# A change to a kernel

A Trainium2 kernel in raw Bass. Each change is traced through the code before it is run; then its result is given, and at the end why.

## The inputs

The reference program's inputs, by name, type and shape:

~~~text
x: float32 [64, 64, 512]
cond_1024: float32 [64, 256]
L0_cond_W3: float32 [256, 512]
L0_cond_b3: float32 [512]
L0_cond_W2: float32 [512, 512]
L0_cond_b2: float32 [512]
L0_ffn_W_base: float32 [512, 512]
L0_ffn_b_base: float32 [512]
L0_ffn_A_s: float32 [512, 16]
L0_ffn_B_s: float32 [16, 512]
L0_ffn_A_r: float32 [6, 512, 16]
L0_ffn_B_r: float32 [6, 16, 512]
L0_ffn_W_router: float32 [512, 6]
L0_ffn_b_router: float32 [6]
~~~

## The kernel

This version passes the check below.

~~~python
import concourse.bass as bass
from concourse import mybir
from contextlib import ExitStack
def adaln_ffn(nc, x, cond, W3, b3, W2, b2, W_base, b_base, A_s, B_s, A_r, B_r, W_router, b_router, out):
    F32 = mybir.dt.float32
    F32R = mybir.dt.float32r
    ALU = mybir.AluOpType
    ACT = mybir.ActivationFunctionType
    AX = mybir.AxisListType
    P = 128
    B, N, D = x.shape
    Q = cond.shape[1]
    E, _, R = A_r.shape
    KC = D // P
    QC = Q // P
    TG = 512
    TT = TG // P
    BG = TG // N
    NG = B * N // TG
    S = 32
    NQ = P // S
    ONE = E
    SH = 16
    RO = 32
    WARM_LOAD, WARM_COPY, WARM_SPLIT = 12, 6, 3
    assert ONE < SH and SH + R <= RO and RO + E * R == P and TT == KC and NG % 2 == 0 and NG >= 4
    x_groups = x.rearrange("b n d -> (b n) d").rearrange("(g t p) d -> g p t d", t=TT, p=P)
    x_quarters = x.rearrange("b n d -> (b n) d").rearrange("(g b i) (q f) -> g q i b f", b=TG // S, i=S, q=NQ)
    out_groups = out.rearrange("b n d -> (b n) d").rearrange("(g t p) d -> g p t d", t=TT, p=P)
    ctx = ExitStack()
    with ctx:
        def sb(name, shape, dt=F32):
            return ctx.enter_context(nc.sbuf_tensor(name, shape, dt))
        def bank(name):
            return ctx.enter_context(nc.psum_tensor(name, [P, 512], F32))
        def sem(name):
            return ctx.enter_context(nc.semaphore(name))
        x_nat = [sb(f"x_nat{i}", [P, TT, D]) for i in range(2)]
        x_quart = [sb(f"x_quart{i}", [P, TG // S, KC * S]) for i in range(2)]
        xT = [sb(f"xT{i}", [P, TG]) for i in range(2)]
        out_nat = [sb(f"out_nat{i}", [P, TT, D]) for i in range(2)]
        vsum = [sb(f"vsum{i}", [P, BG]) for i in range(2)]
        x1_sum = sb("x1_sum", [P, KC, TG])
        x1_full = sb("x1_full", [P, KC, TG])
        x1_hi = [sb(f"x1_hi{i}", [P, KC, TG], F32R) for i in range(2)]
        x1_lo = [sb(f"x1_lo{i}", [P, KC, TG], F32R) for i in range(2)]
        y_full = [sb(f"y_full{i}", [P, TG]) for i in range(2)]
        y_hi = sb("y_hi", [P, KC, TG], F32R)
        y_lo = sb("y_lo", [P, KC, TG], F32R)
        h_sb = sb("h_sb", [P, TG])
        h_head = sb("h_head", [P, P])
        h_nat = sb("h_nat", [P, TT, S])
        gate_logits = h_nat[:, :, 0:E]
        hw_full = sb("hw_full", [P, TG])
        hw_hi = sb("hw_hi", [P, TG], F32R)
        hw_lo = sb("hw_lo", [P, TG], F32R)
        W2_f = sb("W2_f", [P, KC, D])
        Wb_f = sb("Wb_f", [P, KC, D])
        Wd_f = sb("Wd_f", [P, KC, P])
        Wu_f = sb("Wu_f", [P, D])
        W2_hi = sb("W2_hi", [P, KC, D], F32R)
        W2_lo = sb("W2_lo", [P, KC, D], F32R)
        Wb_hi = sb("Wb_hi", [P, KC, D], F32R)
        Wb_lo = sb("Wb_lo", [P, KC, D], F32R)
        Wd_hi = sb("Wd_hi", [P, KC, P], F32R)
        Wd_lo = sb("Wd_lo", [P, KC, P], F32R)
        Wu_hi = sb("Wu_hi", [P, D], F32R)
        Wu_lo = sb("Wu_lo", [P, D], F32R)
        idle = sb("idle", [P, 512], mybir.dt.bfloat16)
        W3_sb = sb("W3_sb", [P, QC, D])
        cond_sb = sb("cond_sb", [B, Q])
        condT = sb("condT", [P, QC, B])
        qT = sb("qT", [P, KC, B])
        b3_sb = sb("b3_sb", [P, KC])
        b2_sb = sb("b2_sb", [P, KC])
        h_bias = sb("h_bias", [P, 1])
        ident = sb("ident", [P, P])
        earlier = sb("earlier", [P, E, E])
        lmax = sb("lmax", [P, TT])
        logit = sb("logit", [P, TT, E])
        diff = sb("diff", [P, TT, E, E])
        tie = sb("tie", [P, TT, E, E])
        beats = sb("beats", [P, TT, E, E])
        rank = sb("rank", [P, TT, E])
        expo = sb("expo", [P, TT, E])
        expo_top = sb("expo_top", [P, TT, E])
        den = sb("den", [P, TT])
        rden = sb("rden", [P, TT])
        w_nat = sb("w_nat", [P, TT, E * R])
        gatesT = sb("gatesT", [P, TG])
        m2_ps = [bank(f"m2_ps{t}") for t in range(TT)]
        m1_ps = [bank(f"m1_ps{m}") for m in range(KC - 1)] + [m2_ps[2]]
        hT = bank("hT")
        q_ps = [hT, m2_ps[0], m2_ps[1], m2_ps[3]]
        x_loaded = [sem(f"x_loaded{i}") for i in range(2)]
        quart_loaded = [sem(f"quart_loaded{i}") for i in range(2)]
        stored = [sem(f"stored{i}") for i in range(2)]
        cond_loaded, W3_loaded, b3_loaded, b2_loaded = sem("cond_loaded"), sem("W3_loaded"), sem("b3_loaded"), sem("b2_loaded")
        W2_loaded = [sem(f"W2_loaded{c}") for c in range(KC)]
        Wb_loaded, Wd_loaded, Wu_loaded = sem("Wb_loaded"), sem("Wd_loaded"), sem("Wu_loaded")
        bias_loaded = sem("bias_loaded")
        idle_ready = sem("idle_ready")
        zeroed, ident_ready, const_ready = sem("zeroed"), sem("ident_ready"), sem("const_ready")
        bias_ready = sem("bias_ready")
        condT_done, condT_copied, q_done, qT_ready = sem("condT_done"), sem("condT_copied"), sem("q_done"), sem("qT_ready")
        W_hi_ready = sem("W_hi_ready")
        W2_lo_ready, Wb_lo_ready, Wd_lo_ready, Wu_lo_ready = sem("W2_lo_ready"), sem("Wb_lo_ready"), sem("Wd_lo_ready"), sem("Wu_lo_ready")
        xT_ready, vsum_ready, x1_sum_ready, x1_full_ready = sem("xT_ready"), sem("vsum_ready"), sem("x1_sum_ready"), sem("x1_full_ready")
        x1_hi_ready, x1_lo_ready = sem("x1_hi_ready"), sem("x1_lo_ready")
        m1_done, y_full_ready, y_hi_ready, y_lo_ready = sem("m1_done"), sem("y_full_ready"), sem("y_hi_ready"), sem("y_lo_ready")
        h_done, h_ready = sem("h_done"), sem("h_ready")
        h_head_ready, logit_ready, expo_ready, gate_step = sem("h_head_ready"), sem("logit_ready"), sem("expo_ready"), sem("gate_step")
        w_ready, wT_done = sem("w_ready"), sem("wT_done")
        hw_ready, hw_hi_ready, hw_lo_ready = sem("hw_ready"), sem("hw_hi_ready"), sem("hw_lo_ready")
        m2_done, out_ready = sem("m2_done"), sem("out_ready")
        GATE_STEPS = 9
        block = ctx.enter_context(nc.Block())
        def per_batch(ap):
            return ap.rearrange("p (b n) -> p b n", n=N)
        def nth(g, par, unit):
            return (g - par) * (unit // 2) + unit
        def steps(eng, step):
            for g in range(3):
                step(g, g % 2)
            with eng.Fori(0, (NG - 4) // 2) as pair:
                for half in range(2):
                    step(pair * 2 + (3 + half), (3 + half) % 2)
            step(NG - 1, (NG - 1) % 2)
        def place(g):
            return tuple(isinstance(g, int) and g == n for n in (0, 1, NG - 1))
        @block.sync
        def _(sp):
            def at(groups, g):
                if isinstance(g, int):
                    return groups[g]
                view = groups[bass.ds(g, 1)]
                return view.rearrange("a p t d -> (a p) t d") if len(view.shape) == 4 else \
                    view.rearrange("a q p t d -> (a q) p t d")
            def load_quarters(g, par):
                quarters = at(x_quarters, g)
                for q in range(NQ):
                    sp.dma_start(x_quart[par][q * S:(q + 1) * S, :, :], quarters[q]).then_inc(quart_loaded[par], 16)
            load_quarters(0, 0)
            sp.dma_start(cond_sb[:, :], cond).then_inc(cond_loaded, 16)
            sp.dma_start(W3_sb[:, :, :], W3.rearrange("(k p) d -> p k d", p=P)).then_inc(W3_loaded, 16)
            for c in range(KC):
                sp.dma_start(W2_f[:, c, :], W2.rearrange("(p c) n -> p c n", c=KC)[:, c, :]).then_inc(W2_loaded[c], 16)
            sp.dma_start(b2_sb[:, :], b2.rearrange("(k p) -> p k", p=P), allow_slow_non_contiguous=True).then_inc(b2_loaded, 16)
            sp.wait_ge(zeroed, 4)
            sp.dma_start(Wd_f[:, :, 0:E], W_router.rearrange("(k p) e -> p k e", p=P)).then_inc(Wd_loaded, 16)
            sp.dma_start(Wd_f[:, :, SH:SH + R], A_s.rearrange("(k p) r -> p k r", p=P)).then_inc(Wd_loaded, 16)
            for k in range(KC):
                sp.dma_start(Wd_f[:, k, RO:P].rearrange("p (e r) -> p e r", r=R),
                             A_r[:, k * P:(k + 1) * P, :].rearrange("e p r -> p e r")).then_inc(Wd_loaded, 16)
            sp.dma_start(Wb_f[:, :, :], W_base.rearrange("(k p) d -> p k d", p=P)).then_inc(Wb_loaded, 16)
            load_quarters(1, 1)
            sp.dma_start(Wu_f[ONE:ONE + 1, :], b_base.rearrange("(a d) -> a d", a=1)).then_inc(Wu_loaded, 16)
            sp.dma_start(Wu_f[SH:SH + R, :], B_s).then_inc(Wu_loaded, 16)
            sp.dma_start(Wu_f[RO:P, :], B_r.rearrange("e r d -> (e r) d")).then_inc(Wu_loaded, 16)
            sp.dma_start(x_nat[0][:, :, :], x_groups[0]).then_inc(x_loaded[0], 16)
            def store(g, par):
                for t in range(TT):
                    sp.wait_ge(out_ready, TT * g + t + 1)
                    sp.dma_start(at(out_groups, g)[:, t, :], out_nat[par][:, t, :]).then_inc(stored[par], 16)
            def step(g, par, first=False):
                if not (isinstance(g, int) and g + 2 >= NG):
                    sp.wait_ge(xT_ready, KC * g + KC)
                    load_quarters(g + 2, par)
                if not first:
                    store(g - 1, 1 - par)
                if not (isinstance(g, int) and g + 1 >= NG):
                    sp.dma_start(x_nat[1 - par][:, :, :], at(x_groups, g + 1)).then_inc(x_loaded[1 - par], 16)
            step(0, 0, first=True)
            with sp.Fori(0, (NG - 4) // 2) as pair:
                for half in range(2):
                    step(pair * 2 + (1 + half), (1 + half) % 2)
            for g in range(NG - 3, NG):
                step(g, g % 2)
            store(NG - 1, (NG - 1) % 2)
            for par in range(2):
                sp.wait_ge(stored[par], 16 * TT * (NG // 2))
        @block.gpsimd
        def _(pool):
            nc.gpsimd.memset(ident[:, :], 0.0).then_inc(zeroed, 1)
            nc.gpsimd.memset(earlier[:, :, :], 1.0).then_inc(zeroed, 1)
            nc.gpsimd.memset(Wd_f[:, :, :], 0.0).then_inc(zeroed, 1)
            nc.gpsimd.memset(Wu_f[:, :], 0.0).then_inc(zeroed, 1)
            pool.wait_ge(zeroed, 2)
            nc.gpsimd.affine_select(out=ident[:, :], in_=ident[:, :], compare_op=ALU.not_equal, fill=1.0,
                                    base=0, pattern=[[-1, P]], channel_multiplier=1).then_inc(ident_ready, 1)
            nc.gpsimd.affine_select(out=earlier[:, :, :], in_=earlier[:, :, :], compare_op=ALU.is_gt, fill=0.0,
                                    base=0, pattern=[[1, E], [-1, E]], channel_multiplier=0).then_inc(const_ready, 1)
            nc.gpsimd.memset(gatesT[0:RO, :], 1.0).then_inc(const_ready, 1)
            def scale(g, c):
                n = KC * g + c
                pool.wait_ge(x1_sum_ready, n + 1)
                if not (isinstance(g, int) and g == 0):
                    pool.wait_ge(x1_lo_ready, n + 1 - KC)
                nc.gpsimd.tensor_tensor(per_batch(x1_full[:, c, :]), per_batch(x1_sum[:, c, :]),
                                        qT[:, c, bass.ds(BG * g, BG)].unsqueeze(2).to_broadcast([P, BG, N]),
                                        ALU.mult).then_inc(x1_full_ready, 1)
            def W_rest(lo, full, hi, n, ready):
                pool.wait_ge(W_hi_ready, n)
                nc.gpsimd.tensor_tensor(lo, full, hi.bitcast(F32), ALU.subtract).then_inc(ready, 1)
            for c in range(KC):
                if c:
                    pool.wait_ge(qT_ready, c + 1)
                    scale(0, c)
                W_rest(W2_lo[:, c, :], W2_f[:, c, :], W2_hi[:, c, :], c + 1, W2_lo_ready)
            W_rest(Wd_lo[:, :, :], Wd_f[:, :, :], Wd_hi[:, :, :], KC + 1, Wd_lo_ready)
            for k in range(KC):
                W_rest(Wb_lo[:, k, :], Wb_f[:, k, :], Wb_hi[:, k, :], KC + 2 + k, Wb_lo_ready)
            scale(1, 0)
            scale(1, 1)
            W_rest(Wu_lo[:, :], Wu_f[:, :], Wu_hi[:, :], 2 * KC + 2, Wu_lo_ready)
            for c in range(2, KC):
                scale(1, c)
            with pool.Fori(2, NG) as g:
                for c in range(KC):
                    scale(g, c)
        @block.scalar
        def _(act):
            act.dma_start(b3_sb[:, :], b3.rearrange("(p c) -> p c", c=KC)).then_inc(b3_loaded, 16)
            act.wait_ge(ident_ready, 1)
            nc.scalar.activation(h_bias[:, :], ident[:, ONE:ONE + 1], ACT.Copy).then_inc(bias_ready, 1)
            act.wait_ge(bias_ready, 1)
            act.dma_start(h_bias[0:E, :], b_router.rearrange("(e a) -> e a", a=1)).then_inc(bias_loaded, 16)
            def x1_split(g, par, c):
                act.wait_ge(x1_full_ready, KC * g + c + 1)
                nc.scalar.activation(x1_hi[par][:, c, :], x1_full[:, c, :], ACT.Copy).then_inc(x1_hi_ready, 1)
            def relu(g, m, first):
                n = KC * g + m
                act.wait_ge(m1_done, n + 1)
                if not (first and m < 2):
                    act.wait_ge(y_lo_ready, n - 1)
                nc.scalar.activation(y_full[m % 2][:, :], m1_ps[m][:, :], ACT.Relu,
                                     bias=b2_sb[:, m:m + 1]).then_inc(y_full_ready, 1)
                nc.scalar.activation(y_hi[:, m, :], m1_ps[m][:, :], ACT.Relu,
                                     bias=b2_sb[:, m:m + 1]).then_inc(y_hi_ready, 1)
            act.wait_ge(condT_done, 1)
            nc.scalar.activation(condT[:, :, :], hT[:, 0:QC * B].rearrange("p (k b) -> p k b", b=B), ACT.Copy).then_inc(condT_copied, 1)
            act.wait_ge(b3_loaded, 16)
            for c in range(KC):
                act.wait_ge(q_done, c + 1)
                nc.scalar.activation(qT[:, c, :], q_ps[c][:, 0:B], ACT.Relu,
                                     bias=b3_sb[:, c:c + 1]).then_inc(qT_ready, 1)
                if c:
                    x1_split(0, 0, c - 1)
                act.wait_ge(W2_loaded[c], 16)
                nc.scalar.activation(W2_hi[:, c, :], W2_f[:, c, :], ACT.Copy).then_inc(W_hi_ready, 1)
            act.wait_ge(Wd_loaded, 16 * (2 + KC))
            nc.scalar.activation(Wd_hi[:, :, :], Wd_f[:, :, :], ACT.Copy).then_inc(W_hi_ready, 1)
            act.wait_ge(Wb_loaded, 16)
            for k in range(KC):
                if k == KC // 2:
                    x1_split(0, 0, KC - 1)
                nc.scalar.activation(Wb_hi[:, k, :], Wb_f[:, k, :], ACT.Copy).then_inc(W_hi_ready, 1)
            act.wait_ge(b2_loaded, 16)
            act.wait_ge(bias_loaded, 16)
            def step(g, par):
                first, second, last = place(g)
                def split(c):
                    if not last:
                        x1_split(g + 1, 1 - par, c)
                for m in range(KC):
                    relu(g, m, first)
                    if not first and m >= (2 if second else 1):
                        split(m - (2 if second else 1))
                if first:
                    act.wait_ge(Wu_loaded, 48)
                    nc.scalar.activation(Wu_hi[:, :], Wu_f[:, :], ACT.Copy).then_inc(W_hi_ready, 1)
                act.wait_ge(h_done, g + 1)
                if not first:
                    act.wait_ge(logit_ready, g)
                for q in range(NQ):
                    nc.scalar.activation(h_head[q * S:(q + 1) * S, :], hT[0:S, q * P:(q + 1) * P], ACT.Identity,
                                         bias=h_bias[0:S, 0:1]).then_inc(h_head_ready, 1)
                if not first:
                    act.wait_ge(hw_ready, g)
                nc.scalar.activation(h_sb[:, :], hT[:, :], ACT.Identity, bias=h_bias[:, 0:1]).then_inc(h_ready, 1)
                if first:
                    split(0)
                    split(1)
                if second:
                    split(2)
                act.wait_ge(logit_ready, g + 1)
                nc.scalar.activation(expo[:, :, :], logit[:, :, :], ACT.Exp).then_inc(expo_ready, 1)
                if first:
                    split(2)
                split(3)
                parts = 2 if last else 1
                for i in range(parts):
                    toks = slice(i * TG // parts, (i + 1) * TG // parts)
                    act.wait_ge(hw_ready, g + 1 + i)
                    nc.scalar.activation(hw_hi[:, toks], hw_full[:, toks], ACT.Copy).then_inc(hw_hi_ready, 1)
            steps(act, step)
        @block.vector
        def _(dve):
            nc.vector.memset(idle[:, :], 0.0).then_inc(idle_ready, 1)
            def turn_x(g, par, c):
                if c == 0:
                    dve.wait_ge(quart_loaded[par], nth(g, par, 16 * NQ))
                nc.vector.transpose(xT[c % 2][:, :], x_quart[par][:, :, :].rearrange("p b (i c) -> p c b i", c=KC)[:, c]).then_inc(xT_ready, 1)
            def sum_x(g, c):
                dve.wait_ge(xT_ready, KC * g + c + 1)
                nc.vector.tensor_reduce(vsum[c % 2][:, :], per_batch(xT[c % 2][:, :]), AX.X,
                                        ALU.add).then_inc(vsum_ready, 1)
            def add_sum(g, c):
                n = KC * g + c
                dve.wait_ge(vsum_ready, n + 1)
                if not (isinstance(g, int) and g == 0):
                    dve.wait_ge(x1_full_ready, n + 1 - KC)
                nc.vector.scalar_tensor_tensor(
                    out=per_batch(x1_sum[:, c, :]), in0=per_batch(xT[c % 2][:, :]), scalar=float(N),
                    in1=vsum[c % 2][:, :].unsqueeze(2).to_broadcast([P, BG, N]),
                    op0=ALU.mult, op1=ALU.add).then_inc(x1_sum_ready, 1)
            def x1_rest(g, par, c):
                dve.wait_ge(x1_hi_ready, KC * g + c + 1)
                nc.vector.tensor_tensor(x1_lo[par][:, c, :], x1_full[:, c, :],
                                        x1_hi[par][:, c, :].bitcast(F32), ALU.subtract).then_inc(x1_lo_ready, 1)
            def y_rest(g, m):
                dve.wait_ge(y_hi_ready, KC * g + m + 1)
                nc.vector.tensor_tensor(y_lo[:, m, :], y_full[m % 2][:, :],
                                        y_hi[:, m, :].bitcast(F32), ALU.subtract).then_inc(y_lo_ready, 1)
            turn_x(0, 0, 0)
            sum_x(0, 0)
            add_sum(0, 0)
            turn_x(0, 0, 1)
            sum_x(0, 1)
            dve.wait_ge(x1_sum_ready, 1)
            dve.wait_ge(qT_ready, 1)
            nc.vector.tensor_tensor(per_batch(x1_full[:, 0, :]), per_batch(x1_sum[:, 0, :]),
                                    qT[:, 0, 0:BG].unsqueeze(2).to_broadcast([P, BG, N]),
                                    ALU.mult).then_inc(x1_full_ready, 1)
            add_sum(0, 1)
            x1_rest(0, 0, 0)
            for c in range(2, KC):
                turn_x(0, 0, c)
                sum_x(0, c)
                add_sum(0, c)
                x1_rest(0, 0, c - 1)
            x1_rest(0, 0, KC - 1)
            dve.wait_ge(const_ready, 2)
            def rank_experts(g):
                done = GATE_STEPS * g
                dve.wait_ge(h_head_ready, NQ * (g + 1))
                nc.vector.transpose(h_nat[:, :, :], h_head[:, :].rearrange("p (b i) -> p b i", i=S)).then_inc(gate_step, 1)
                dve.wait_ge(gate_step, done + 1)
                nc.vector.tensor_reduce(lmax[:, :], gate_logits, AX.X, ALU.max).then_inc(gate_step, 1)
                dve.wait_ge(gate_step, done + 2)
                nc.vector.tensor_tensor(logit[:, :, :], gate_logits,
                                        lmax[:, :].unsqueeze(2).to_broadcast([P, TT, E]),
                                        ALU.subtract).then_inc(logit_ready, 1)
                dve.wait_ge(logit_ready, g + 1)
                nc.vector.tensor_tensor(diff[:, :, :, :],
                                        logit[:, :, :].unsqueeze(2).to_broadcast([P, TT, E, E]),
                                        logit[:, :, :].unsqueeze(3).to_broadcast([P, TT, E, E]),
                                        ALU.subtract).then_inc(gate_step, 1)
                dve.wait_ge(gate_step, done + 3)
                flat = "p t e j -> p t (e j)"
                nc.vector.scalar_tensor_tensor(
                    out=tie[:, :, :, :].rearrange(flat), in0=diff[:, :, :, :].rearrange(flat), scalar=0.0,
                    in1=earlier[:, :, :].rearrange("p e j -> p (e j)").unsqueeze(1).to_broadcast([P, TT, E * E]),
                    op0=ALU.is_ge, op1=ALU.mult).then_inc(gate_step, 1)
                dve.wait_ge(gate_step, done + 4)
                nc.vector.scalar_tensor_tensor(
                    out=beats[:, :, :, :].rearrange(flat), in0=diff[:, :, :, :].rearrange(flat), scalar=0.0,
                    in1=tie[:, :, :, :].rearrange(flat), op0=ALU.is_gt, op1=ALU.max).then_inc(gate_step, 1)
                dve.wait_ge(gate_step, done + 5)
                nc.vector.tensor_reduce(rank[:, :, :], beats[:, :, :, :], AX.X, ALU.add).then_inc(gate_step, 1)
            def gates(g):
                done = GATE_STEPS * g
                dve.wait_ge(expo_ready, g + 1)
                nc.vector.tensor_reduce(den[:, :], expo[:, :, :], AX.X, ALU.add).then_inc(gate_step, 1)
                dve.wait_ge(gate_step, done + 7)
                nc.vector.scalar_tensor_tensor(out=expo_top[:, :, :], in0=rank[:, :, :], scalar=1.5,
                                               in1=expo[:, :, :], op0=ALU.is_lt, op1=ALU.mult).then_inc(gate_step, 1)
                nc.vector.reciprocal(rden[:, :], den[:, :]).then_inc(gate_step, 1)
                dve.wait_ge(gate_step, done + 9)
                nc.vector.tensor_tensor(w_nat[:, :, :].rearrange("p t (e r) -> p t e r", r=R),
                                        expo_top[:, :, :].unsqueeze(3).to_broadcast([P, TT, E, R]),
                                        rden[:, :].unsqueeze(2).unsqueeze(3).to_broadcast([P, TT, E, R]),
                                        ALU.mult).then_inc(w_ready, 1)
            def turn_gates(g, quarters):
                for q in quarters:
                    for f in range(1, NQ):
                        nc.vector.transpose(gatesT[f * S:(f + 1) * S, q * P:(q + 1) * P],
                                            w_nat[q * S:(q + 1) * S, :, (f - 1) * S:f * S]).then_inc(wT_done, 1)
                dve.wait_ge(wT_done, (NQ - 1) * (NQ * g + q + 1))
            def weigh(g, toks, n):
                if not (isinstance(n, int) and n == 1):
                    dve.wait_ge(hw_hi_ready, n - 1)
                dve.wait_ge(h_ready, g + 1)
                nc.vector.tensor_tensor(hw_full[:, toks], h_sb[:, toks], gatesT[:, toks], ALU.mult).then_inc(hw_ready, 1)
            def hw_rest(toks, n):
                dve.wait_ge(hw_hi_ready, n)
                nc.vector.tensor_tensor(hw_lo[:, toks], hw_full[:, toks], hw_hi[:, toks].bitcast(F32),
                                        ALU.subtract).then_inc(hw_lo_ready, 1)
            def add_x(g, par, tiles):
                for t in tiles:
                    if t == 0:
                        if not (isinstance(g, int) and g < 2):
                            dve.wait_ge(stored[par], (g - par) * (8 * TT))
                        dve.wait_ge(x_loaded[par], nth(g, par, 16))
                    dve.wait_ge(m2_done, TT * g + t + 1)
                    nc.vector.tensor_tensor(out_nat[par][:, t, :], m2_ps[t][:, :], x_nat[par][:, t, :],
                                            ALU.add).then_inc(out_ready, 1)
            def step(g, par):
                first, second, last = place(g)
                def turn(*chunks):
                    for c in () if last else chunks:
                        turn_x(g + 1, 1 - par, c)
                def total(*chunks):
                    for c in () if last else chunks:
                        sum_x(g + 1, c)
                        add_sum(g + 1, c)
                def rest(*chunks):
                    for c in () if last else chunks:
                        x1_rest(g + 1, 1 - par, c)
                if first:
                    turn(0)
                    total(0)
                    y_rest(g, 0)
                    turn(1)
                    y_rest(g, 1)
                    sum_x(g + 1, 1)
                    y_rest(g, 2)
                    add_sum(g + 1, 1)
                    y_rest(g, 3)
                    turn(2)
                    total(2)
                elif second:
                    y_rest(g, 0)
                    add_x(g - 1, 1 - par, [0])
                    y_rest(g, 1)
                    add_x(g - 1, 1 - par, [1, 2, 3])
                    turn(0)
                    total(0)
                    turn(1)
                    y_rest(g, 2)
                    total(1)
                    rest(0)
                    y_rest(g, 3)
                    rest(1)
                    turn(2)
                    total(2)
                else:
                    turn(0)
                    total(0)
                    y_rest(g, 0)
                    turn(1)
                    add_x(g - 1, 1 - par, [0])
                    y_rest(g, 1)
                    add_x(g - 1, 1 - par, [1, 2, 3])
                    total(1)
                    rest(0)
                    turn(2)
                    y_rest(g, 2)
                    total(2)
                    rest(1)
                    turn(3)
                    y_rest(g, 3)
                    total(3)
                rank_experts(g)
                gates(g)
                if first:
                    rest(0)
                if first or second:
                    turn(3)
                    total(3)
                if first:
                    rest(1)
                dve.wait_ge(w_ready, g + 1)
                rest(2)
                if first or second:
                    turn_gates(g, [0, 1])
                    rest(3)
                    turn_gates(g, [2, 3])
                    weigh(g, slice(0, TG), g + 1)
                    hw_rest(slice(0, TG), g + 1)
                elif not last:
                    rest(3)
                    turn_gates(g, range(NQ))
                    weigh(g, slice(0, TG), g + 1)
                    hw_rest(slice(0, TG), g + 1)
                else:
                    front, back = slice(0, TG // 2), slice(TG // 2, TG)
                    turn_gates(g, [0, 1])
                    weigh(g, front, g + 1)
                    turn_gates(g, [2])
                    hw_rest(front, g + 1)
                    turn_gates(g, [3])
                    weigh(g, back, g + 2)
                    hw_rest(back, g + 2)
            steps(dve, step)
            add_x(NG - 1, (NG - 1) % 2, range(TT))
        @block.tensor
        def _(pe):
            def keep_warm(n):
                for _ in range(n):
                    nc.tensor.matmul(m2_ps[2][:, :], idle[:, 0:P], idle[:, :], start=True, stop=True)
            pe.wait_ge(idle_ready, 1)
            keep_warm(WARM_LOAD)
            pe.wait_ge(ident_ready, 1)
            pe.wait_ge(cond_loaded, 16)
            for k in range(QC):
                last = nc.tensor.transpose(hT[:, k * B:(k + 1) * B], cond_sb[:, k * P:(k + 1) * P], ident[0:B, 0:B])
            last.then_inc(condT_done, 1)
            keep_warm(WARM_COPY)
            def product(psum, terms, start, stop):
                for i, (lhsT, rhs) in enumerate(terms):
                    mm = nc.tensor.matmul(psum, lhsT, rhs, start=start and i == 0,
                                          stop=stop and i == len(terms) - 1)
                return mm
            def m1(g, par, m):
                cols = slice(m * P, (m + 1) * P)
                if m == KC - 1:
                    pe.wait_ge(out_ready, TT * (g - 1) + 3)
                for k in range(KC):
                    if m == 0:
                        pe.wait_ge(x1_lo_ready, KC * g + k + 1)
                    mm = product(m1_ps[m][:, :], [(W2_hi[:, k, cols], x1_hi[par][:, k, :]),
                                                 (W2_hi[:, k, cols], x1_lo[par][:, k, :]),
                                                 (W2_lo[:, k, cols], x1_hi[par][:, k, :])], k == 0, k == KC - 1)
                mm.then_inc(m1_done, 1)
            def m1_first():
                def chunk(m, k, W, x1):
                    return nc.tensor.matmul(m1_ps[m][:, :], W[:, k, m * P:(m + 1) * P], x1[0][:, k, :],
                                            start=k == 0 and W is W2_hi and x1 is x1_hi,
                                            stop=k == KC - 1 and x1 is x1_lo)
                for k in range(KC - 1):
                    pe.wait_ge(x1_hi_ready, k + 1)
                    pe.wait_ge(W_hi_ready, k + 1)
                    for m in range(KC):
                        chunk(m, k, W2_hi, x1_hi)
                    pe.wait_ge(W2_lo_ready, k + 1)
                    for m in range(KC):
                        chunk(m, k, W2_lo, x1_hi)
                    pe.wait_ge(x1_lo_ready, k + 1)
                    for m in range(KC):
                        chunk(m, k, W2_hi, x1_lo)
                pe.wait_ge(W2_lo_ready, KC)
                pe.wait_ge(x1_hi_ready, KC)
                for m in range(KC):
                    chunk(m, KC - 1, W2_hi, x1_hi)
                    chunk(m, KC - 1, W2_lo, x1_hi)
                    if m == 0:
                        pe.wait_ge(x1_lo_ready, KC)
                    chunk(m, KC - 1, W2_hi, x1_lo).then_inc(m1_done, 1)
            def h(g, k, first):
                if k == 0 and first:
                    pe.wait_ge(Wd_lo_ready, 1)
                elif k == 0:
                    pe.wait_ge(h_ready, g)
                pe.wait_ge(y_hi_ready, KC * g + k + 1)
                product(hT[:, :], [(Wd_hi[:, k, :], y_hi[:, k, :]),
                                   (Wd_lo[:, k, :], y_hi[:, k, :])], k == 0, False)
                pe.wait_ge(y_lo_ready, KC * g + k + 1)
                mm = product(hT[:, :], [(Wd_hi[:, k, :], y_lo[:, k, :])], False, k == KC - 1)
                if k == KC - 1:
                    mm.then_inc(h_done, 1)
            def m2(t, k, first):
                toks = slice(t * P, (t + 1) * P)
                if first and t == 0:
                    pe.wait_ge(Wb_lo_ready, k + 1)
                product(m2_ps[t][:, :], [(y_hi[:, k, toks], Wb_hi[:, k, :]),
                                        (y_hi[:, k, toks], Wb_lo[:, k, :]),
                                        (y_lo[:, k, toks], Wb_hi[:, k, :])], k == 0, False)
            def up(tiles, n):
                for i, t in enumerate(tiles):
                    toks = slice(t * P, (t + 1) * P)
                    if i == 0:
                        pe.wait_ge(hw_hi_ready, n)
                    product(m2_ps[t][:, :], [(hw_hi[:, toks], Wu_hi[:, :]),
                                            (hw_hi[:, toks], Wu_lo[:, :])], False, False)
                    if i == 0:
                        pe.wait_ge(hw_lo_ready, n)
                    product(m2_ps[t][:, :], [(hw_lo[:, toks], Wu_hi[:, :])], False, True).then_inc(m2_done, 1)
            pe.wait_ge(W3_loaded, 16)
            pe.wait_ge(condT_copied, 1)
            for c in range(KC):
                for k in range(QC):
                    mm = nc.tensor.matmul(q_ps[c][:, 0:B], W3_sb[:, k, :].rearrange("p (f c) -> p c f", c=KC)[:, c],
                                          condT[:, k, :], start=(k == 0), stop=(k == QC - 1))
                mm.then_inc(q_done, 1)
            keep_warm(WARM_SPLIT)
            def step(g, par):
                first, second, last = place(g)
                if first:
                    m1_first()
                else:
                    m1(g, par, 0)
                    m1(g, par, 1)
                    up(range(TT), g)
                    for m in range(2, KC):
                        m1(g, par, m)
                for k in range(KC - 1):
                    h(g, k, first)
                    if first:
                        m2(0, k, first)
                if not first:
                    m2(0, 0, first)
                    m2(0, 1, first)
                h(g, KC - 1, first)
                if not first:
                    m2(0, 2, first)
                m2(0, 3, first)
                if not first:
                    pe.wait_ge(out_ready, TT * g)
                others = [(t, k) for t in range(1, TT) for k in range(KC)]
                if not last:
                    for t, k in others:
                        m2(t, k, first)
                    if first:
                        pe.wait_ge(Wu_lo_ready, 1)
                else:
                    for t, k in others[:-3]:
                        m2(t, k, first)
                    up(range(TT // 2), g + 1)
                    for t, k in others[-3:]:
                        m2(t, k, first)
                    up(range(TT // 2, TT), g + 2)
            steps(pe, step)
_INS = ['x', 'cond_1024', 'L0_cond_W3', 'L0_cond_b3', 'L0_cond_W2', 'L0_cond_b2', 'L0_ffn_W_base', 'L0_ffn_b_base',
        'L0_ffn_A_s', 'L0_ffn_B_s', 'L0_ffn_A_r', 'L0_ffn_B_r', 'L0_ffn_W_router', 'L0_ffn_b_router']
_OUTS = [((64, 64, 512), 'float32')]
def kernel(**inputs):
    import numpy as _np
    import concourse.bacc as _bacc
    from concourse import mybir as _mybir
    from concourse.bass_utils import run_bass_kernel_spmd as _run
    nc = _bacc.Bacc("TRN2", target_bir_lowering=False, num_devices=1)
    arrays, args = {}, []
    for name in _INS:
        a = _np.ascontiguousarray(inputs[name])
        arrays[f"in_{name}_dram"] = a
        args.append(nc.dram_tensor(f"in_{name}_dram", a.shape, _mybir.dt.from_np(a.dtype), kind="ExternalInput").ap())
    for i, (shape, dtype) in enumerate(_OUTS):
        dt = _mybir.dt.from_np(_np.dtype(dtype))
        args.append(nc.dram_tensor(f"out_{i}_dram", shape, dt, kind="ExternalOutput").ap())
    adaln_ffn(nc, *args)
    r = _run(nc, [arrays], core_ids=[0])
    return r.results[0]["out_0_dram"]
~~~

## The check

Each version is built for the chip and then run in the instruction-level simulator with its race detector on. The run must end, and the outputs must be finite and agree with the reference within bounds. A version can fail by a data race, a semaphore race, a deadlock, NaN or inf, wrong values, a read of memory that it has not written, or a refusal by the build. The simulator fills memory that was never written with NaN and refuses most reads of bytes that still belong to an earlier tile.

## Change 1, to the kernel above

~~~diff
--- before.py
+++ after.py
@@ -22,7 +22,7 @@
     ONE = E
     SH = 16
     RO = 32
-    WARM_LOAD, WARM_COPY, WARM_SPLIT = 12, 6, 3
+    WARM_LOAD, WARM_TILE, WARM_SPLIT = 7, 1, 3
     assert ONE < SH and SH + R <= RO and RO + E * R == P and TT == KC and NG % 2 == 0 and NG >= 4
     x_groups = x.rearrange("b n d -> (b n) d").rearrange("(g t p) d -> g p t d", t=TT, p=P)
     x_quarters = x.rearrange("b n d -> (b n) d").rearrange("(g b i) (q f) -> g q i b f", b=TG // S, i=S, q=NQ)
@@ -39,6 +39,7 @@
         x_quart = [sb(f"x_quart{i}", [P, TG // S, KC * S]) for i in range(2)]
         xT = [sb(f"xT{i}", [P, TG]) for i in range(2)]
         out_nat = [sb(f"out_nat{i}", [P, TT, D]) for i in range(2)]
+        vsum_head = sb("vsum_head", [P, KC, BG])
         vsum = [sb(f"vsum{i}", [P, BG]) for i in range(2)]
         x1_sum = sb("x1_sum", [P, KC, TG])
         x1_full = sb("x1_full", [P, KC, TG])
@@ -91,8 +92,11 @@
         m2_ps = [bank(f"m2_ps{t}") for t in range(TT)]
         m1_ps = [bank(f"m1_ps{m}") for m in range(KC - 1)] + [m2_ps[2]]
         hT = bank("hT")
-        q_ps = [hT, m2_ps[0], m2_ps[1], m2_ps[3]]
+        q_ps = m1_ps
+        head_ps = [m2_ps[0], m2_ps[1], m2_ps[3], hT]
         x_loaded = [sem(f"x_loaded{i}") for i in range(2)]
+        head_loaded = [sem(f"head_loaded{t}") for t in range(TT)]
+        head_turned = sem("head_turned")
         quart_loaded = [sem(f"quart_loaded{i}") for i in range(2)]
         stored = [sem(f"stored{i}") for i in range(2)]
         cond_loaded, W3_loaded, b3_loaded, b2_loaded = sem("cond_loaded"), sem("W3_loaded"), sem("b3_loaded"), sem("b2_loaded")
@@ -105,6 +109,7 @@
         condT_done, condT_copied, q_done, qT_ready = sem("condT_done"), sem("condT_copied"), sem("q_done"), sem("qT_ready")
         W_hi_ready = sem("W_hi_ready")
         W2_lo_ready, Wb_lo_ready, Wd_lo_ready, Wu_lo_ready = sem("W2_lo_ready"), sem("Wb_lo_ready"), sem("Wd_lo_ready"), sem("Wu_lo_ready")
+        vsum_head_ready = sem("vsum_head_ready")
         xT_ready, vsum_ready, x1_sum_ready, x1_full_ready = sem("xT_ready"), sem("vsum_ready"), sem("x1_sum_ready"), sem("x1_full_ready")
         x1_hi_ready, x1_lo_ready = sem("x1_hi_ready"), sem("x1_lo_ready")
         m1_done, y_full_ready, y_hi_ready, y_lo_ready = sem("m1_done"), sem("y_full_ready"), sem("y_hi_ready"), sem("y_lo_ready")
@@ -118,7 +123,9 @@
         def per_batch(ap):
             return ap.rearrange("p (b n) -> p b n", n=N)
         def nth(g, par, unit):
-            return (g - par) * (unit // 2) + unit
+            return (g + par) * (unit // 2)
+        def turned(g, c):
+            return KC * (g - 1) + c + 1
         def steps(eng, step):
             for g in range(3):
                 step(g, g % 2)
@@ -140,31 +147,30 @@
                 quarters = at(x_quarters, g)
                 for q in range(NQ):
                     sp.dma_start(x_quart[par][q * S:(q + 1) * S, :, :], quarters[q]).then_inc(quart_loaded[par], 16)
-            load_quarters(0, 0)
-            sp.dma_start(cond_sb[:, :], cond).then_inc(cond_loaded, 16)
-            sp.dma_start(W3_sb[:, :, :], W3.rearrange("(k p) d -> p k d", p=P)).then_inc(W3_loaded, 16)
+            for t in range(TT):
+                sp.dma_start(x_nat[0][:, t, :], x_groups[0][:, t, :]).then_inc(head_loaded[t], 16)
             for c in range(KC):
                 sp.dma_start(W2_f[:, c, :], W2.rearrange("(p c) n -> p c n", c=KC)[:, c, :]).then_inc(W2_loaded[c], 16)
-            sp.dma_start(b2_sb[:, :], b2.rearrange("(k p) -> p k", p=P), allow_slow_non_contiguous=True).then_inc(b2_loaded, 16)
+            sp.dma_start(Wb_f[:, :, :], W_base.rearrange("(k p) d -> p k d", p=P)).then_inc(Wb_loaded, 16)
             sp.wait_ge(zeroed, 4)
             sp.dma_start(Wd_f[:, :, 0:E], W_router.rearrange("(k p) e -> p k e", p=P)).then_inc(Wd_loaded, 16)
             sp.dma_start(Wd_f[:, :, SH:SH + R], A_s.rearrange("(k p) r -> p k r", p=P)).then_inc(Wd_loaded, 16)
             for k in range(KC):
                 sp.dma_start(Wd_f[:, k, RO:P].rearrange("p (e r) -> p e r", r=R),
                              A_r[:, k * P:(k + 1) * P, :].rearrange("e p r -> p e r")).then_inc(Wd_loaded, 16)
-            sp.dma_start(Wb_f[:, :, :], W_base.rearrange("(k p) d -> p k d", p=P)).then_inc(Wb_loaded, 16)
             load_quarters(1, 1)
+            sp.dma_start(b2_sb[:, :], b2.rearrange("(k p) -> p k", p=P), allow_slow_non_contiguous=True).then_inc(b2_loaded, 16)
             sp.dma_start(Wu_f[ONE:ONE + 1, :], b_base.rearrange("(a d) -> a d", a=1)).then_inc(Wu_loaded, 16)
             sp.dma_start(Wu_f[SH:SH + R, :], B_s).then_inc(Wu_loaded, 16)
             sp.dma_start(Wu_f[RO:P, :], B_r.rearrange("e r d -> (e r) d")).then_inc(Wu_loaded, 16)
-            sp.dma_start(x_nat[0][:, :, :], x_groups[0]).then_inc(x_loaded[0], 16)
             def store(g, par):
                 for t in range(TT):
                     sp.wait_ge(out_ready, TT * g + t + 1)
                     sp.dma_start(at(out_groups, g)[:, t, :], out_nat[par][:, t, :]).then_inc(stored[par], 16)
             def step(g, par, first=False):
                 if not (isinstance(g, int) and g + 2 >= NG):
-                    sp.wait_ge(xT_ready, KC * g + KC)
+                    if not first:
+                        sp.wait_ge(xT_ready, turned(g, KC - 1))
                     load_quarters(g + 2, par)
                 if not first:
                     store(g - 1, 1 - par)
@@ -194,8 +200,7 @@
             def scale(g, c):
                 n = KC * g + c
                 pool.wait_ge(x1_sum_ready, n + 1)
-                if not (isinstance(g, int) and g == 0):
-                    pool.wait_ge(x1_lo_ready, n + 1 - KC)
+                pool.wait_ge(x1_lo_ready, n + 1 - KC)
                 nc.gpsimd.tensor_tensor(per_batch(x1_full[:, c, :]), per_batch(x1_sum[:, c, :]),
                                         qT[:, c, bass.ds(BG * g, BG)].unsqueeze(2).to_broadcast([P, BG, N]),
                                         ALU.mult).then_inc(x1_full_ready, 1)
@@ -203,9 +208,6 @@
                 pool.wait_ge(W_hi_ready, n)
                 nc.gpsimd.tensor_tensor(lo, full, hi.bitcast(F32), ALU.subtract).then_inc(ready, 1)
             for c in range(KC):
-                if c:
-                    pool.wait_ge(qT_ready, c + 1)
-                    scale(0, c)
                 W_rest(W2_lo[:, c, :], W2_f[:, c, :], W2_hi[:, c, :], c + 1, W2_lo_ready)
             W_rest(Wd_lo[:, :, :], Wd_f[:, :, :], Wd_hi[:, :, :], KC + 1, Wd_lo_ready)
             for k in range(KC):
@@ -220,6 +222,8 @@
                     scale(g, c)
         @block.scalar
         def _(act):
+            act.dma_start(cond_sb[:, :], cond).then_inc(cond_loaded, 16)
+            act.dma_start(W3_sb[:, :, :], W3.rearrange("(k p) d -> p k d", p=P)).then_inc(W3_loaded, 16)
             act.dma_start(b3_sb[:, :], b3.rearrange("(p c) -> p c", c=KC)).then_inc(b3_loaded, 16)
             act.wait_ge(ident_ready, 1)
             nc.scalar.activation(h_bias[:, :], ident[:, ONE:ONE + 1], ACT.Copy).then_inc(bias_ready, 1)
@@ -238,16 +242,26 @@
                 nc.scalar.activation(y_hi[:, m, :], m1_ps[m][:, :], ACT.Relu,
                                      bias=b2_sb[:, m:m + 1]).then_inc(y_hi_ready, 1)
             act.wait_ge(condT_done, 1)
-            nc.scalar.activation(condT[:, :, :], hT[:, 0:QC * B].rearrange("p (k b) -> p k b", b=B), ACT.Copy).then_inc(condT_copied, 1)
+            nc.scalar.activation(condT[:, :, :], m1_ps[0][:, 0:QC * B].rearrange("p (k b) -> p k b", b=B), ACT.Copy).then_inc(condT_copied, 1)
             act.wait_ge(b3_loaded, 16)
-            for c in range(KC):
+            def q_relu(c):
                 act.wait_ge(q_done, c + 1)
                 nc.scalar.activation(qT[:, c, :], q_ps[c][:, 0:B], ACT.Relu,
                                      bias=b3_sb[:, c:c + 1]).then_inc(qT_ready, 1)
-                if c:
-                    x1_split(0, 0, c - 1)
+            def W2_split(c):
                 act.wait_ge(W2_loaded[c], 16)
                 nc.scalar.activation(W2_hi[:, c, :], W2_f[:, c, :], ACT.Copy).then_inc(W_hi_ready, 1)
+            q_relu(0)
+            W2_split(0)
+            q_relu(1)
+            x1_split(0, 0, 0)
+            W2_split(1)
+            q_relu(2)
+            q_relu(3)
+            x1_split(0, 0, 1)
+            W2_split(2)
+            W2_split(3)
+            x1_split(0, 0, 2)
             act.wait_ge(Wd_loaded, 16 * (2 + KC))
             nc.scalar.activation(Wd_hi[:, :, :], Wd_f[:, :, :], ACT.Copy).then_inc(W_hi_ready, 1)
             act.wait_ge(Wb_loaded, 16)
@@ -300,16 +314,16 @@
             def turn_x(g, par, c):
                 if c == 0:
                     dve.wait_ge(quart_loaded[par], nth(g, par, 16 * NQ))
+                if c >= 2 or not (isinstance(g, int) and g == 1):
+                    dve.wait_ge(x1_sum_ready, KC * g + c - 1)
                 nc.vector.transpose(xT[c % 2][:, :], x_quart[par][:, :, :].rearrange("p b (i c) -> p c b i", c=KC)[:, c]).then_inc(xT_ready, 1)
             def sum_x(g, c):
-                dve.wait_ge(xT_ready, KC * g + c + 1)
+                dve.wait_ge(xT_ready, turned(g, c))
                 nc.vector.tensor_reduce(vsum[c % 2][:, :], per_batch(xT[c % 2][:, :]), AX.X,
                                         ALU.add).then_inc(vsum_ready, 1)
             def add_sum(g, c):
-                n = KC * g + c
-                dve.wait_ge(vsum_ready, n + 1)
-                if not (isinstance(g, int) and g == 0):
-                    dve.wait_ge(x1_full_ready, n + 1 - KC)
+                dve.wait_ge(vsum_ready, turned(g, c))
+                dve.wait_ge(x1_full_ready, KC * g + c + 1 - KC)
                 nc.vector.scalar_tensor_tensor(
                     out=per_batch(x1_sum[:, c, :]), in0=per_batch(xT[c % 2][:, :]), scalar=float(N),
                     in1=vsum[c % 2][:, :].unsqueeze(2).to_broadcast([P, BG, N]),
@@ -322,24 +336,33 @@
                 dve.wait_ge(y_hi_ready, KC * g + m + 1)
                 nc.vector.tensor_tensor(y_lo[:, m, :], y_full[m % 2][:, :],
                                         y_hi[:, m, :].bitcast(F32), ALU.subtract).then_inc(y_lo_ready, 1)
-            turn_x(0, 0, 0)
-            sum_x(0, 0)
-            add_sum(0, 0)
-            turn_x(0, 0, 1)
-            sum_x(0, 1)
-            dve.wait_ge(x1_sum_ready, 1)
-            dve.wait_ge(qT_ready, 1)
-            nc.vector.tensor_tensor(per_batch(x1_full[:, 0, :]), per_batch(x1_sum[:, 0, :]),
-                                    qT[:, 0, 0:BG].unsqueeze(2).to_broadcast([P, BG, N]),
-                                    ALU.mult).then_inc(x1_full_ready, 1)
-            add_sum(0, 1)
+            def sum_head(c):
+                dve.wait_ge(head_turned, c + 1)
+                nc.vector.tensor_reduce(vsum_head[:, c, :], per_batch(head_ps[c][:, :]), AX.X,
+                                        ALU.add).then_inc(vsum_head_ready, 1)
+                dve.wait_ge(vsum_head_ready, c + 1)
+                nc.vector.scalar_tensor_tensor(
+                    out=per_batch(head_ps[c][:, :]), in0=per_batch(head_ps[c][:, :]), scalar=float(N),
+                    in1=vsum_head[:, c, :].unsqueeze(2).to_broadcast([P, BG, N]),
+                    op0=ALU.mult, op1=ALU.add).then_inc(x1_sum_ready, 1)
+            def scale_head(c):
+                dve.wait_ge(qT_ready, c + 1)
+                dve.wait_ge(x1_sum_ready, c + 1)
+                nc.vector.tensor_tensor(per_batch(x1_full[:, c, :]), per_batch(head_ps[c][:, :]),
+                                        qT[:, c, 0:BG].unsqueeze(2).to_broadcast([P, BG, N]),
+                                        ALU.mult).then_inc(x1_full_ready, 1)
+            sum_head(0)
+            sum_head(1)
+            scale_head(0)
+            scale_head(1)
+            sum_head(2)
             x1_rest(0, 0, 0)
-            for c in range(2, KC):
-                turn_x(0, 0, c)
-                sum_x(0, c)
-                add_sum(0, c)
-                x1_rest(0, 0, c - 1)
-            x1_rest(0, 0, KC - 1)
+            scale_head(2)
+            x1_rest(0, 0, 1)
+            sum_head(3)
+            scale_head(3)
+            x1_rest(0, 0, 2)
+            x1_rest(0, 0, 3)
             dve.wait_ge(const_ready, 2)
             def rank_experts(g):
                 done = GATE_STEPS * g
@@ -401,7 +424,10 @@
                     if t == 0:
                         if not (isinstance(g, int) and g < 2):
                             dve.wait_ge(stored[par], (g - par) * (8 * TT))
-                        dve.wait_ge(x_loaded[par], nth(g, par, 16))
+                        if not (isinstance(g, int) and g == 0):
+                            dve.wait_ge(x_loaded[par], nth(g, par, 16))
+                    if isinstance(g, int) and g == 0:
+                        dve.wait_ge(head_loaded[t], 16)
                     dve.wait_ge(m2_done, TT * g + t + 1)
                     nc.vector.tensor_tensor(out_nat[par][:, t, :], m2_ps[t][:, :], x_nat[par][:, t, :],
                                             ALU.add).then_inc(out_ready, 1)
@@ -504,9 +530,16 @@
             pe.wait_ge(ident_ready, 1)
             pe.wait_ge(cond_loaded, 16)
             for k in range(QC):
-                last = nc.tensor.transpose(hT[:, k * B:(k + 1) * B], cond_sb[:, k * P:(k + 1) * P], ident[0:B, 0:B])
+                last = nc.tensor.transpose(m1_ps[0][:, k * B:(k + 1) * B], cond_sb[:, k * P:(k + 1) * P], ident[0:B, 0:B])
             last.then_inc(condT_done, 1)
-            keep_warm(WARM_COPY)
+            for t in range(TT):
+                pe.wait_ge(head_loaded[t], 16)
+                for c in range(KC):
+                    turn = nc.tensor.transpose(head_ps[c][:, t * P:(t + 1) * P],
+                                               x_nat[0][:, t, :].rearrange("p (f c) -> p c f", c=KC)[:, c], ident[:, :])
+                    if t == TT - 1:
+                        turn.then_inc(head_turned, 1)
+                keep_warm(WARM_TILE if t < TT - 1 else WARM_SPLIT)
             def product(psum, terms, start, stop):
                 for i, (lhsT, rhs) in enumerate(terms):
                     mm = nc.tensor.matmul(psum, lhsT, rhs, start=start and i == 0,
@@ -583,7 +616,6 @@
                     mm = nc.tensor.matmul(q_ps[c][:, 0:B], W3_sb[:, k, :].rearrange("p (f c) -> p c f", c=KC)[:, c],
                                           condT[:, k, :], start=(k == 0), stop=(k == QC - 1))
                 mm.then_inc(q_done, 1)
-            keep_warm(WARM_SPLIT)
             def step(g, par):
                 first, second, last = place(g)
                 if first:
~~~

### Trace

1. The hunks in order.
 - `WARM_*` counts change, and `vsum_head` [P, 4, BG] is added.
 - `q_ps = m1_ps`, `head_ps = [m2_ps[0], m2_ps[1], m2_ps[3], hT]`; semaphores `head_loaded[4]`, `head_turned`, `vsum_head_ready` are new.
 - `nth` changes and `turned` is added.
 - Sync: `load_quarters(0, 0)` is replaced by four tile loads into `x_nat[0]`; `cond`/`W3` leave the queue, `Wb`/`b2` move, and the first `xT_ready` wait goes.
 - Pool: `scale(0, c)` and its `qT_ready` waits go.
 - Scalar: loads `cond` and `W3`, copies `condT` from `m1_ps[0]`, and reorders `q_relu`, `W2_split`, `x1_split`.
 - Vector: `turn_x` gains an `x1_sum_ready` wait, the counts shift, `sum_head`/`scale_head` work in PSUM, and `add_x(0)` waits on `head_loaded`.
 - Tensor: cond transposes go to `m1_ps[0]`, 16 x transposes go to `head_ps`, and `keep_warm` moves ahead of the q products.

2. `nth` for `quart_loaded`, unit 64: g=1 gives 2*32=64, g=2 gives 64, g=3 gives 128, g=4 gives 128. Group 0 no longer loads quarters, so parity 0 has received 64 when group 2 lands. For `x_loaded`, unit 16: g=1 gives 16, g=2 gives 16, g=4 gives 32. Parity 0 first receives its 16 from the group 2 load, because group 0 uses `head_loaded`. The counts agree.

3. `turned(g, c)`: group 1 gives 1..4 and group 2 gives 5..8, matching `xT_ready` and `vsum_ready`, which group 0 no longer increments. `x1_sum_ready` still gets four from `sum_head`, so pool's n+1 stays correct. For sync, step 0 loads group 2 into `x_quart[0]`, which nobody has used. Step 1 waits for 4 before group 3 overwrites `x_quart[1]`, so all four group 1 transposes are done. A middle step g=4 waits for 16, the right total. The last `load_quarters` is issued at g=NG-3.

4. Is `xT[c % 2]` overwritten too soon? The new wait is `KC * g + c - 1`. At g=1, c=2 it asks for 5, which is the sum of group 1 chunk 0, the last reader of `xT[0]`. At g=2, c=0 it asks for 7, group 1 chunk 2. At g=1, c=0 and c=1 the buffers are fresh. Closed.

5. Pool lost `pool.wait_ge(qT_ready, c + 1)`. Does `scale(1, c)` read an unordered `qT`? It waits for `x1_lo_ready` at c+1. Vector reached `x1_rest(0, 0, c)` only after `scale_head(c)`, which waited for `qT_ready` c+1. That chain covers both `qT` and the reuse of `x1_full[:, c]`.

6. The head operands. Tile t of `x_nat[0]` is written by DMA and waited for with `head_loaded[t]`. The view `(f c) -> p c f` puts element 4f+c on partition f, which agrees with `W2` loaded as `(p c) n` and with the quarter layout. The outputs are fp32 in `head_ps`. Vector reads one PSUM tensor and one SBUF tensor per instruction, and its PSUM writes are 4-byte; the Trainium skill's PSUM page allows both. `vsum_head_ready` and `x1_sum_ready` order the same-engine dependences. The final transpose for chunk c increments `head_turned`, and later transposes touch other banks. `keep_warm` writes `m2_ps[2]`, not a head bank.

7. Are the head banks free when the feed-forward uses them? `h` writes `hT` and `m2` writes `m2_ps[0]` only after `m1_first`, which waits for `x1_lo_ready` 4. Vector's `scale_head(3)` lies before that increment. Closed. The refill of `x_nat[0]` with group 2 follows `store(0)`, hence `out_ready` 4 and `m2_done`, which follows the transposes on the tensor queue.

8. The q banks now resolve to `m1_ps[0]`, `m1_ps[1]`, `m1_ps[2]` and `m2_ps[2]`. For c=0, the cond transposes sit in `m1_ps[0]`, and the q product waits for `condT_copied`, so that reuse is ordered. The last `keep_warm` before the products writes `m2_ps[2]` from the same engine, also in order.

9. After the q products the tensor queue enters `m1_first`. Does something make it wait for all four `q_relu` reads? At k=0 the lines are `pe.wait_ge(x1_hi_ready, k + 1)` and `pe.wait_ge(W_hi_ready, k + 1)`, both for 1. Then `for m in range(KC): chunk(m, k, W2_hi, x1_hi)` writes `m1_ps[0]`, `m1_ps[1]`, `m1_ps[2]`, `m1_ps[3]` with `start` true. The scalar queue runs:
 - `q_relu(0)`;
 - `W2_split(0)`, giving `W_hi_ready` 1;
 - `q_relu(1)`;
 - `x1_split(0, 0, 0)`, giving `x1_hi_ready` 1;
 - `W2_split(1)`;
 - `q_relu(2)`, `q_relu(3)`.
 
 Banks 0 and 1 are covered, since their reads precede the increment in the FIFO. The reads `q_ps[2][:, 0:B]` and `q_ps[3][:, 0:B]` come after both increments.

10. Another edge might cover them. `scale_head(2)` and `scale_head(3)` need `qT_ready` 3 and 4, but their effects reach the tensor queue only through `x1_hi_ready` 3 or `x1_lo_ready` 3 and 4, waited for at later k. `x1_hi_ready` 2 would prove all four reads, yet it is requested only at k=1. `W2_lo_ready` 1 comes after the first four chunks and follows only `W2_split(0)`. Nothing closes the gap. The tensor engine may overwrite `m1_ps[2]` and `m2_ps[2]` while scalar is running `W2_split(1)`, which may itself await its DMA. The old banks, `hT` and `m2_ps[0/1/3]`, were disjoint from `m1_ps`.

11. Does any wait cycle stop the run earlier? Scalar's `x1_split(0, 0, 0)` needs `scale_head(0)`, which needs `head_turned` 2 and `qT_ready` 1, both reachable. `x1_split(0, 0, 1)` needs `qT_ready` 2, already given. `x1_rest(0, 0, 3)` needs the split inside the `Wb` loop, which needs only DMAs and `scale_head(3)`. No cycle. PSUM stays at eight banks.

12. Weighing: counts, layout and operand rules hold. The fault is the unordered pair of tensor write against scalar read in `m1_ps[2]`, and again in `m1_ps[3]` = `m2_ps[2]`, at the first k of group 0. It is missing from the wait graph on any schedule. The Trainium skill's PSUM page also counts two engines on one bank and quadrant as a collision. Wrong `qT` values could follow, but the race should be reported first.

Verdict before the run: it fails with a data race (chance of passing: 4 in 100).

### Result

The version failed with a data race.

~~~text
PsumBankConflict: PSUM bank conflict (core 0): PE WRITE(m1_ps2) and the earlier Activation READ(m1_ps2) both use PSUM bank 6, partitions 0-31, and nothing orders them: the earlier instruction is Activation instruction #12 and engine PE is only synchronized with Activation instructions through #10.
Prior Instruction I-381 : ACT Activation wait:S[q_done]>=3 out=[dt.float32@qT_set+128:[[256, 128], [1, 64]]] in=[dt.float32@m1_ps2_set:[[512, 128], [1, 64]], dt.float32@b3_sb_set+2:[[4, 128], [1, 1]], 1, 0] func=ActivationFunctionType.Relu  update:S[qT_ready]++1
Current Instruction I-1411 :  PE Matmult out=[dt.float32@m1_ps2_set:[[512, 128], [1, 512]]] in=[dt.float32r@x1_hi0_set:[[2048, 128], [1, 512]], dt.float32r@W2_hi_set+256:[[2048, 128], [1, 128]]] start_tensor_calc=True stop_tensor_calc=False tile_size=(128, 128) tile_position=(0, 0) 
~~~

## Trying a fix

Steps 9 and 10 found this. I-381, the scalar read of `m1_ps2` waiting for `q_done` 3, is `q_relu(2)`; I-1411 is the k=0, m=2 chunk. `PE` is synchronized with scalar only through #10, while the read is #12. `q_relu(3)` on `m2_ps[2]` needs the same edge.

~~~diff
--- before.py
+++ after.py
@@ -562,4 +562,5 @@
                                             start=k == 0 and W is W2_hi and x1 is x1_hi,
                                             stop=k == KC - 1 and x1 is x1_lo)
+                pe.wait_ge(qT_ready, KC)
                 for k in range(KC - 1):
                     pe.wait_ge(x1_hi_ready, k + 1)
~~~

`qT_ready` reaches 4 only after all four `q_relu` reads, so both shared banks are free before any group 0 chunk. The count is final and only scalar raises it. Scalar needs the finished q products, DMAs and `scale_head(0)` to get there, none of which waits for `m1_first`, so no cycle appears. The first chunks may start later. The remaining risk is a hidden fault in the in-place PSUM work or the shifted counts, which trace clean. Chance of passing: 90 in 100.

The patched version passed the check.

The run confirms that the wait for `qT_ready` 4 orders all four reads before the first chunks; the patched version was not run on a chip. It cures the fault but orders more than needed: chunks m=0 and m=1 at k=0 were already covered and lose their overlap with `W2_split(1)`. A wait before m=2 would suffice. The forecast's "both shared banks" is wrong: `q_ps = m1_ps` shares four, two of them uncovered.

## Why change 1 failed

The deciding rule is in the race message and in the Trainium skill's PSUM page: accesses by two engines to one bank and quadrant must be ordered. Before the change no such wait was needed, because `q_ps` lay outside the banks of `m1_ps`. A chip could be harmed: the page reports an error status and wrong read data for overlap, and a late `W2_loaded[1]` lets the product overwrite values before `qT` takes them.

The trace in hindsight. The verdict before the run was right. Step 9 decided it, by setting the two waits for 1 against the scalar order, and step 10 rightly found nothing to close the gap at k=0. One statement in step 10 is false: the effects reach the tensor queue "only through `x1_hi_ready` 3 or `x1_lo_ready` 3 and 4". `x1_lo_ready` 2 also follows `scale_head(2)`, hence `qT_ready` 3, and `x1_hi_ready` 4 is waited for too. All of these come after the first four chunks, so the finding stands. Step 6 is inexact in saying that Vector reads one PSUM and one SBUF tensor per instruction: the `tensor_reduce` in `sum_head` reads only the PSUM bank, which the limit of one PSUM input also allows. The failing run reported the `m1_ps[2]` pair and not the `m1_ps[3]` pair, which rests on the code; the patched version's wait covers both.

To carry over. When small results move into PSUM banks that a later product overwrites, check that the overwriting engine waits for each bank's read, and list which reads come after the increment it waits on in the reader's queue.
